# A change to a kernel

A Trainium2 kernel in raw Bass. Each change is traced through the code before it is run; then its result is given, and at the end why.

## The inputs

From the reference program:

~~~python
kernel_name = 'mk_gnn_ffn_d1_gnn_r8_0d09bc'
_drawn_inputs = setup_inputs
def setup_inputs(seed: int=0):
    np.random.seed(seed)
    _w = jnp.asarray
    def _rec_inputs():
        import jax
        import jax.numpy as jnp
        _gk = jax.random.key(seed)
        x = -0.000125 + 0.9999 * jax.random.normal(jax.random.fold_in(_gk, 1), (8192, 512), jnp.float32)
        src = jax.random.randint(jax.random.fold_in(_gk, 2), (131072,), 0, 8192, jnp.int32)
        dst = jax.random.randint(jax.random.fold_in(_gk, 3), (131072,), 0, 8192, jnp.int32)
        _o = jnp.argsort(dst, stable=True)
        src = src[_o]
        dst = dst[_o]
        edge_weight = jax.random.uniform(jax.random.fold_in(_gk, 12), (131072,), jnp.float32, 0.0, 0.999998)
        return (x, src, dst, edge_weight)
    x, src, dst, edge_weight = _rec_inputs()
    def _L0_gnn_setup():
        import jax, jax.numpy as jnp
        import numpy as np
        N_NODES = 8192
        N_EDGES = 65536
        FEAT_DIM = 512
        EMBED_DIM = 512
        key = jax.random.key(seed)
        k1, k2, k3, k4, k5 = jax.random.split(key, 5)
        x = jax.random.normal(k1, (N_NODES, FEAT_DIM), dtype=jnp.float32)
        limit = float(np.sqrt(6.0 / (EMBED_DIM + FEAT_DIM)))
        weight = jax.random.uniform(k2, (EMBED_DIM, FEAT_DIM), dtype=jnp.float32, minval=-limit, maxval=limit)
        row = jax.random.randint(k3, (N_EDGES,), 0, N_NODES, dtype=jnp.int64)
        col = jax.random.randint(k4, (N_EDGES,), 0, N_NODES, dtype=jnp.int64)
        vals = jax.random.uniform(k5, (N_EDGES,), dtype=jnp.float32)
        return {'x': x, 'weight': weight, 'row': row, 'col': col, 'vals': vals}
    _L0_gnn_all = _L0_gnn_setup()
    _L0_gnn_in = {k: v for k, v in _L0_gnn_all.items() if k in ('weight',)}
    del _L0_gnn_all
    def _L0_ffn_setup():
        import jax, jax.numpy as jnp
        import numpy as np
        MARK_AX = 0
        OP_MUL = 1
        OPCODE_BASE = 2
        ALU_LO, ALU_HI = (64, 80)
        AX_CARRY_LO, AX_CARRY_HI = (96, 112)
        OUTPUT_LO, OUTPUT_HI = (128, 144)
        NIB_A, NIB_B, RESULT, OP_START = (0, 1, 2, 3)
        GE_DIM = 160
        N_POS = 8
        N_LAYERS = 7
        OPCODE = 27
        def _decode_nibble(x16):
            return jnp.argmax(x16 > 0.5, axis=-1).astype(x16.dtype)
        key = jax.random.key(seed)
        k1, k2, k3 = jax.random.split(key, 3)
        x_bd = jax.random.uniform(k1, (4, 1024, 512), dtype=jnp.float32)
        W = jax.random.normal(k2, (N_LAYERS, GE_DIM, GE_DIM), dtype=jnp.float32) * 0.05
        b = jax.random.normal(k3, (N_LAYERS, GE_DIM), dtype=jnp.float32) * 0.01
        return {'x_bd': x_bd, 'W': W, 'b': b}
    _L0_ffn_all = _L0_ffn_setup()
    _L0_ffn_in = {k: v for k, v in _L0_ffn_all.items() if k in ('W', 'b')}
    del _L0_ffn_all
    return {'x': x, 'src': src, 'dst': dst, 'edge_weight': edge_weight, 'L0_gnn_weight': _L0_gnn_in['weight'], 'L0_ffn_W': _L0_ffn_in['W'], 'L0_ffn_b': _L0_ffn_in['b']}
def setup_inputs(seed=0):
    import zlib
    import numpy as np
    out = dict(_drawn_inputs(seed))
    spreads = {}
    factors = {}
    for name, (base, spread) in spreads.items():
        noise = np.random.default_rng([zlib.crc32(name.encode()), seed]).standard_normal(out[name].shape)
        drawn = base * np.exp(spread * noise) if base else spread * noise
        out[name] = jnp.asarray(drawn.astype(out[name].dtype))
    for name, factor in factors.items():
        out[name] = (out[name] * factor).astype(out[name].dtype)
    return out
~~~

## The kernel

This version passes the check below. Parts that the changes do not touch are left out, as marked.

~~~python
# ... lines 1 to 4 stand in the diff
I32 = mybir.dt.int32
I16 = mybir.dt.int16
BF16 = mybir.dt.bfloat16
ALU = mybir.AluOpType
ACT = mybir.ActivationFunctionType
AX_X = mybir.AxisListType.X
def gnn_ffn(nc, x, src, dst, edge_weight, gnn_w, ffn_w, ffn_b, out):
    P = 128
    N, D = x.shape
# ... lines 14 to 25 stand in the diff
    SR = 8
    AGG = 4
    BEHIND = 2
    TURN_SLOTS = 6
# ... lines 30 to 35 stand in the diff
    LH = L - 2
    NT = 4
    QUARTERS = 4
# ... lines 39 to 43 left out
    GS = 216
    PASSES = -(-SLOTS // GS)
    MARK_AX, OP_MUL, OPVAL = 0, 1, 2 + 27
    IN_A, IN_B, IN_OP, RESULT = 0, 1, 3 + 27, 2
# ... lines 48 to 54 stand in the diff
            if k > 7:
                yield "turn", k, 0
                for _ in range(TURN_SLOTS):
                    yield "rest", k, 0
                yield "turned", k, 0
            yield "flip", k, 0
            for j in reversed(range(min(k, 7) if k <= 7 else 7, k) if k > 7 else range(k)):
                yield "keys", k, j
                yield "weights", k, j
            if 7 < k < QB:
                yield "turn", k, 1
                for _ in range(TURN_SLOTS):
                    yield "rest", k, 1
                yield "turned", k, 1
                for j in reversed(range(7)):
                    yield "keys", k, j
                    yield "weights", k, j
        yield "index", 0, 0
        yield "source", 0, 0
        for what in ("maxima", "counts", "rows"):
            yield what + " summed", 0, 0
            for _ in range(TURN_SLOTS):
# ... lines 77 to 100 stand in the diff
            return ctx.enter_context(nc.sbuf_tensor(name, shape, dt))
        def sem(name):
            return ctx.enter_context(nc.semaphore(name))
        h_dram = nc.dram_tensor("h_rows", [N, D], F32, kind="Internal").ap()
        x1 = sb("x1", [P, T, D])
        EARLY = 2 * LH * 2 * GP + 4 * GP + 4 * 2 * GS
        AT_S = RING * D
# ... lines 108 to 116 stand in the diff
            def carve(n, dt=F32):
                at[0] += n
                assert at[0] <= end, (at[0], end)
                v = region[:, at[0] - n:at[0]]
                return v if dt == F32 else v.bitcast(dt)
            return carve
        carve = carver(0, AT_IOTA)
# ... lines 124 to 130 left out
        carve = carver(AT_EARLY, AT_IOTA)
        all_fwT = carve(2 * LH * 2 * GP)[0:GP, :]
        fwT = all_fwT.rearrange("p (h l e) -> p h l e", h=2, l=LH)
        all_fw_in = carve(4 * GP)[0:GP, :]
        fw_in = all_fw_in.rearrange("p (s e) -> p s e", s=2)
        act_f = carve(4 * 2 * GS)[0:GP, :].rearrange("p (b h n) -> p b h n", b=2, h=2)
# ... lines 137 to 145 stand in the diff
        swaps = [rest[:, i * NC // 2:(i + 1) * NC // 2].bitcast(I32) for i in range(2)]
        low_kept = rest[:, NC:NC + NC // 2]
# ... lines 148 to 157 stand in the diff
        hot = carve(NH * 2 * 16).rearrange("p (t s j) -> p t s j", t=NH, s=2)
        f_twice = carve(NH)
        f_both = carve(NH)
        f_both_i = carve(3 * NH, I32).rearrange("p (s t) -> p s t", s=3)
# ... lines 162 to 175 left out
        carve = carver(AT_IOTA, AT_DATA)
# ... lines 177 to 190 left out
        before = sb("before", [P, P])
        ones = sb("ones", [P, P])
# ... lines 193 to 196 left out
        top_f = sb("top_f", [P, NC // P])
        top_i = sb("top_i", [P, NC // P], I32)
        m_col = sb("m_col", [T, 1])
# ... lines 200 to 210 left out
        bias = sb("bias", [GP, 2, L - 1])
        fw_out = sb("fw_out", [GP, 2])
        b_out = sb("b_out", [1, 1])
# ... lines 214 to 234 stand in the diff
        s_sd, s_rstd = sem("x_deviations"), sem("x_deviations_inverted")
        s_tr, s_tev, s_mm, s_hev = sem("x_transposed"), sem("xT_ready"), sem("multiplied"), sem("h_evacuated")
        s_hst = [sem(f"h_stored{u}") for u in range(4)]
# ... lines 238 to 246 left out
        s_fz = sem("ffn_in_cleared")
# ... lines 248 to 271 left out
        def counters(eng, *names):
            found = [ctx.enter_context(eng.register(name)) for name in names]
            for register in found:
                eng.reg_mov(register, 0)
            return found
        def at_least(eng, semaphore, value):
            if not (isinstance(value, int) and value == 0):
                eng.wait_ge(semaphore, value)
        def not_below_zero(eng, loaded, wanted):
            for of, to in zip(loaded, wanted):
# ... lines 282 to 289 stand in the diff
            return (eng.snap(walk[k], min_val=g * T + 1 + first_t, max_val=g * T + 1 + last_t),
                    eng.snap(walk[k + 1], min_val=g * NC + 1 + i - last_t, max_val=g * NC + 1 + i - first_t))
# ... lines 292 to 298 stand in the diff
                    turns += 1
                steps += SORT_STEPS.get(what, 0)
                buffer ^= what == "weights"
            return steps, buffer
# ... lines 303 to 311 left out
            eng.tensor_tensor(picks, picks, wide(all_rstd, 3), ALU.mult)
            eng.tensor_tensor(nib, nib, wide(all_rstd, 64), ALU.mult).then_inc(s_norm, 1)
        @block.sync
# ... lines 315 to 321 stand in the diff
                             x[i * n * P:(i + 1) * n * P, :].rearrange("(t p) f -> p t f", p=P)).then_inc(s_x[i], 16)
            load_edges(0)
            sp.dma_start(w_load, gnn_w.rearrange("(k p) f -> p k f", p=P)).then_inc(s_w, 16)
            for i in range(LOADS):
                load_x(i)
            load_edges(1)
            for n in range(T):
                sp.wait_ge(s_hev, n + 1)
                sp.dma_start(h_dram[n * P:(n + 1) * P, :], h_out[:, n % 4, :]).then_inc(s_hst[n % 4], 16)
            def load_ffn():
                sp.wait_ge(s_fz, 4)
                for h in range(2):
                    sp.dma_start(fw_load[:, h, :, :], ffn_w[1:L - 1, h * GH:(h + 1) * GH, :].rearrange("l e d -> e l d")
                                 ).then_inc(s_fw, 16)
                with nc.allow_non_contiguous_dma(reason="columns of the first layer, and the biases: a few hundred words"):
# ... lines 337 to 340 left out
                    for h in range(2):
                        e = slice(h * GH, (h + 1) * GH)
                        sp.dma_start(bias[0:GH, h, :], ffn_b[0:L - 1, e].rearrange("l e -> e l")).then_inc(s_fb, 16)
                        sp.dma_start(fw_out[0:GH, h:h + 1], ffn_w[L - 1, RESULT:RESULT + 1, e].rearrange("a e -> e a")
                                     ).then_inc(s_fb, 16)
                    sp.dma_start(b_out[:, :], ffn_b[L - 1:L, RESULT:RESULT + 1]).then_inc(s_fb, 16)
            ends = counters(sp, *[f"chunk_end{k}" for k in range(AHEAD)])
            ended = counters(sp, "chunk_ended")
            def landed(c):
                sp.wait_ge(s_gat[c % RING], 16 * (c // RING + 1))
                sp.sem_inc(s_landed, 1)
            def free(c):
                g, i = divmod(c, NC)
# ... lines 354 to 360 stand in the diff
            for c in range(CH):
                landed(c)
                if c >= BEHIND:
# ... lines 364 to 368 left out
            def store_hots(h):
                for k in range(h * (QT // NH), (h + 1) * (QT // NH)):
                    t = slice(k * NH, (k + 1) * NH)
                    sp.wait_ge(s_hot, k + 1)
                    sp.dma_start(out_v[:, t, 0:late], x1[:, t, 0:late]).then_inc(s_out, 16)
# ... lines 374 to 382 left out
        def _(pool):
# ... lines 384 to 416 left out
        def _(act):
# ... lines 418 to 443 left out
            def x_deviations(b):
                act.wait_ge(s_sum, sums[0])
                act.activation(x_sd[:, b * LT:(b + 1) * LT], x_sq[:, b * LT:(b + 1) * LT], ACT.Sqrt, bias=eps[:, 0:1],
                               scale=1.0 / D).then_inc(s_sd, 1)
            def w_out(k):
                act.wait_ge(s_wtr, k + 1)
                act.activation(wT[:, k, :], bank(k), ACT.Copy).then_inc(s_wev, 1)
            def xT_out(n):
                act.wait_ge(s_tr, n + 1)
                if n >= 2:
                    act.wait_ge(s_mm, n - 1)
                act.activation(xT[:, n % 2, :, :].rearrange("p k n -> p (k n)"), bank(XT_BANK + n % 2), ACT.Copy
                               ).then_inc(s_tev, 1)
            def h_rows_out(n):
                act.wait_ge(s_mm, n + 1)
                if n % LT == 0:
                    act.wait_ge(s_rstd, n // LT + 1)
# ... lines 461 to 472 stand in the diff
                        x_sums(n)
                        yield
                    x_means(b)
                    yield
                    for n in range(b * LT, (b + 1) * LT):
# ... lines 478 to 488 left out
            some_statistics(LT)
            xT_out(0)
            some_statistics(LT + 2)
            for n in range(T):
# ... lines 493 to 506 stand in the diff
                act.activation(bank((u + 1) % AGG), x1[:, u % T, :], ACT.Copy).then_inc(s_seed, 1)
            ends = counters(act, *[f"tile_end{k}" for k in range(AHEAD)])
            ended = counters(act, "tile_ended")
# ... lines 510 to 531 stand in the diff
                    act.activation(neg_mean[:, :], all_sum[:, n:n + 1], ACT.Copy, scale=-1.0 / D).then_inc(s_ev, 1)
                    act.wait_ge(s_ev, 2 * n + 1)
                    act.activation(bank(LOW_BANK), x1[:, n, :], ACT.Square, bias=neg_mean[:, 0:1],
# ... lines 535 to 537 left out
            act.activation(all_sd[:, :], all_sq[:, :], ACT.Sqrt, bias=eps[:, 0:1], scale=1.0 / D).then_inc(s_alldev, 1)
            act.wait_ge(s_fwt, 1)
            for l in range(LH):
                for h in range(2):
                    last = act.activation(fwT[0:GH, h, l, :].rearrange("p (s e) -> p s e", s=2)[:, :, 0:GH],
# ... lines 543 to 547 left out
            layers, single = counters(act, "layers_wanted", "act_alone")
# ... lines 549 to 557 left out
            def layers_of_pass(between):
                for l in range(L - 1):
                    act.reg_add(layers, layers, 1)
                    for e in range(2):
                        act.wait_ge(s_fs[e], layers)
                        act.activation(act_f[:, l % 2, e, :], bank(2 * (l % 2) + e)[0:GP, 0:2 * GS], ACT.Relu,
                                       bias=bias[:, e, l:l + 1]).then_inc(s_fa[e], 1)
# ... lines 565 to 583 left out
        def _(dve):
            steps = [0]
            def step(ins):
                steps[0] += 1
                ins.then_inc(s_v, 1)
                dve.wait_ge(s_v, steps[0])
# ... lines 590 to 595 left out
            def sort_edges(g):
                done = turns = now = half = 0
                def pairs(a, j):
                    v = a.rearrange("p (b s d) -> p b s d", s=2, d=1 << (j if j < 7 else j - 7))
# ... lines 600 to 606 stand in the diff
                                          ALU.logical_shift_left, ALU.bitwise_or).then_inc(s_sort[g], 1)
                        dve.wait_ge(s_edge[g][1], 16)
                        dve.wait_ge(s_sort[g], 1)
                        dve.tensor_tensor(keys[0].bitcast(I32), keys[1].bitcast(I32), dst_i[g], ALU.bitwise_or
                                          ).then_inc(s_sort[g], 1)
                        dve.wait_ge(s_edge[g][2], 16)
                        done += 2
                    elif what == "flip":
                        a = keys[now]
                        dve.wait_ge(s_sort[g], done)
                        if k == 1:
                            v = a.rearrange("p (b q) -> p b q", q=4)[:, :, 2:4]
                            dve.tensor_scalar(v, v, -1.0, None, ALU.mult).then_inc(s_sort[g], 1)
# ... lines 620 to 623 left out
                        elif k == 7:
                            v = a.rearrange("p (b s q) -> p b s q", s=2, q=64)
                            dve.tensor_scalar(v[:, :, 0, :], v[:, :, 0, :], odd_sign[:, 0:1], None, ALU.mult)
                            dve.tensor_scalar(v[:, :, 1, :], v[:, :, 1, :], odd_sign[:, 1:2], None, ALU.mult
                                              ).then_inc(s_sort[g], 1)
                        else:
                            u = 1 << (k - 8)
                            v = a.rearrange("p (b q) -> p b q", q=min(4 * u, NC))[:, :, u:min(3 * u, NC)]
                            dve.tensor_scalar(v, v, -1.0, None, ALU.mult).then_inc(s_sort[g], 1)
                        done += 1
                        dve.wait_ge(s_sort[g], done)
                    elif what == "keys":
                        low, high = pairs(keys[now], j)
# ... lines 637 to 643 stand in the diff
                            dve.wait_ge(s_wgt_in[g], turns)
                        dve.wait_ge(s_sort[g], done)
                        dve.tensor_copy(kept, low_w).then_inc(s_sort[g], 1)
                        dve.wait_ge(s_sort[g], done + 1)
                        dve.tensor_tensor(to_low, low, high, ALU.min).then_inc(s_sort[g], 1)
                        done += 3
                    elif what == "weights":
                        dve.wait_ge(s_sort[g], done - 1)
                        dve.copy_predicated(low_w, swap, high_w).then_inc(s_sort[g], 1)
                        dve.wait_ge(s_sort[g], done)
                        dve.tensor_tensor(to_high, low, high, ALU.max).then_inc(s_sort[g], 1)
                        dve.wait_ge(s_sort[g], done + 1)
                        dve.copy_predicated(high_w, swap, kept).then_inc(s_sort[g], 1)
                        done += 3
                        now = 1 - now
# ... lines 659 to 672 stand in the diff
                                          ).then_inc(s_index, 1)
                    elif what == "source":
                        src_i = keys[1 - now].bitcast(I32)
                        step(dve.tensor_scalar(src_i, keys[now].bitcast(I32), KEY, N - 1,
                                               ALU.logical_shift_right, ALU.bitwise_and))
# ... lines 678 to 684 stand in the diff
                        dve.tensor_tensor(below.rearrange("p (b t) -> p b t", t=T),
                                          iota_p[:, 0:T].unsqueeze(1).to_broadcast([P, NC // P, T]),
                                          top_f[:, :].unsqueeze(2).to_broadcast([P, NC // P, T]), ALU.is_ge
                                          ).then_inc(s_fin[g], 1)
# ... lines 689 to 698 stand in the diff
                                          ).then_inc(s_fin[g], 1)
                    elif what == "rows":
# ... lines 701 to 712 stand in the diff
            inverted = [0]
            def invert(b):
# ... lines 715 to 748 stand in the diff
                dve.memset(cleared, 0.0)
            dve.memset(zero_row[:, :], 0.0)
# ... lines 751 to 866 left out
        def _(pe):
            pe.wait_ge(s_const, 4)
            pe.wait_ge(s_wc, KD)
            for k in range(KD):
                for j in range(KD):
                    last = pe.transpose(bank(k)[:, j * P:(j + 1) * P], w_load[:, j, k * P:(k + 1) * P], ident[:, :])
                last.then_inc(s_wtr, 1)
            def turn_x(n):
# ... lines 875 to 878 left out
                for k in range(KD):
                    last = pe.transpose(bank(XT_BANK + n % 2)[:, k * P:(k + 1) * P], x1[:, n, k * P:(k + 1) * P], ident[:, :])
                last.then_inc(s_tr, 1)
            def multiply(n):
# ... lines 883 to 887 left out
                for k in range(KD):
                    last = pe.matmul(bank(n % 4), xT[:, n % 2, k, :], wT[:, k, :], start=(k == 0), stop=(k == KD - 1))
                last.then_inc(s_mm, 1)
            def turn_edges(g, turn):
                steps, buffer = progress(turn)
                pe.wait_ge(s_sort[g], steps - 1)
                if turn or g:
                    pe.wait_ge(s_key_in[g if turn else g - 1], turn if turn else TURNS)
                for b in range(NC // P):
                    last = pe.transpose(bank(KEY_BANK)[:, b * P:(b + 1) * P], keys[buffer][:, b * P:(b + 1) * P], ident[:, :])
                last.then_inc(s_turn_k[g], 1)
                pe.wait_ge(s_sort[g], steps)
                if turn or g:
                    pe.wait_ge(s_wgt_in[g if turn else g - 1], turn if turn else TURNS)
                for b in range(NC // P):
                    last = pe.transpose(bank(WEIGHT_BANK)[:, b * P:(b + 1) * P], weight[g][:, b * P:(b + 1) * P], ident[:, :])
                last.then_inc(s_turn_w[g], 1)
            def turn_maxima(g):
                steps, buffer = progress(TURNS)
                pe.wait_ge(s_sort[g], steps)
                for b in range(NC // P):
                    last = pe.transpose(bank(KEY_BANK)[:, b * P:(b + 1) * P], keys[buffer][:, b * P:(b + 1) * P], ident[:, :])
                last.then_inc(s_stair[g], 1)
            def sum_counts(g):
# ... lines 912 to 941 stand in the diff
                if i == 0:
                    pe.wait_ge(s_tab, g + 1)
                if i % AHEAD == 0:
                    pe.reg_load(walk, stair[row_of(g), i:i + AHEAD, :].rearrange("p i w -> p (i w)"))
                not_below_zero(pe, walk[2 * (i % AHEAD):2 * (i % AHEAD) + 2], wanted)
                tile, chunk = placed(pe, walk, g, i)
                slot = g * NS + i
                pe.wait_ge(s_op, slot + 1)
                pe.wait_ge(s_landed, wanted[1])
                pe.wait_ge(s_seed, wanted[0])
# ... lines 952 to 974 stand in the diff
            for l in range(LH):
                for d in range(2):
                    for e in range(2):
                        o = l * D + d * G + e * GH
                        last = pe.transpose(psum[0:GH, o:o + GH], fw_load[:, e, l, d * GH:(d + 1) * GH],
                                            ident[0:GH, 0:GH])
            last.then_inc(s_fwt, 1)
# ... lines 982 to 984 left out
            layers, pass_no, single = counters(pe, "layers_done", "passes_done", "pe_alone")
# ... lines 986 to 992 left out
            def pack_tiles(h, g):
# ... lines 994 to 997 left out
                for i in range(NT):
                    last = pe.matmul(bank(5 + 2 * (g % 2))[0:5, i * P:(i + 1) * P], f_in[:, k * NT + i, :],
                                     slot_hot[:, g * NT + i, :], start=True, stop=True)
                last.then_inc(s_pk, 1)
            def spread_tiles(h, g):
# ... lines 1003 to 1005 left out
                for i in range(NT):
                    b = pe.snap(base[i], min_val=0, max_val=SLOTS)
                    last = pe.matmul(bank(6)[:, i * P:(i + 1) * P], ones_b[:, :], answer[:, bass.ds(b, P)],
                                     start=True, stop=True)
                last.then_inc(s_sp, 1)
            def one_pass(slots, between):
                for l in range(L - 1):
                    if l:
                        pe.reg_add(layers, layers, 1)
                    for e in range(2):
                        to = bank(2 * (l % 2) + e)[0:GP, 0:2 * GS]
                        rows = slice(e * GP, (e + 1) * GP)
                        if l == 0:
                            for s in range(2):
                                last = pe.matmul(to[:, s * GS:(s + 1) * GS], fw_in[:, s, rows], packed[:, slots],
                                                 start=True, stop=True)
                        else:
                            for d in range(2):
                                if e == 0:
                                    pe.wait_ge(s_fa[d], layers)
                                last = pe.matmul(to, fwT[:, d, l - 1, rows], act_f[:, (l - 1) % 2, d, :],
# ... lines 1027 to 1066 left out
def kernel(**inputs):
# ... lines 1068 to 1073 left out
    for name in _INS:
        a = _np.ascontiguousarray(inputs[name])
        arrays[f"in_{name}"] = a
        args.append(nc.dram_tensor(f"in_{name}", a.shape, _mybir.dt.from_np(a.dtype), kind="ExternalInput").ap())
    args.append(nc.dram_tensor("out_0", inputs["x"].shape, _mybir.dt.float32, kind="ExternalOutput").ap())
# ... lines 1079 to 1081 left out
~~~

## The check

Each version is built for the chip and then run in the instruction-level simulator with its race detector on. The run must end, and the outputs must be finite and agree with the reference within bounds. A version can fail by a data race, a semaphore race, a deadlock, NaN or inf, wrong values, a read of memory that it has not written, or a refusal by the build. The simulator fills memory that was never written with NaN and refuses most reads of bytes that still belong to an earlier tile.

## Change 1, to the kernel above

~~~diff
--- before.py
+++ after.py
@@ -1,4 +1,5 @@
 from contextlib import ExitStack
+from itertools import chain, islice
 import concourse.bass as bass
 from concourse import mybir
 F32 = mybir.dt.float32
@@ -14,12 +15,12 @@
     E = src.shape[0]
     T = N // P
     KD = D // P
-    HALVES = 2
-    NC = E // (P * HALVES)
+    PARTS = 4
+    NC = E // (P * PARTS)
     NS = NC + T - 1
     NSP = NC + T
     AHEAD = 8
-    CH = HALVES * NC
+    CH = PARTS * NC
     KEY = 13
     QB = (NC * P).bit_length() - 1
     RING = 8
@@ -30,6 +31,7 @@
     FFN_AT = 16
     LOADS = 16
     LT = T // LOADS
+    LAST_STEPS = 12
     L, G = ffn_w.shape[0], ffn_w.shape[1]
     GH = G // 2
     GP = 96
@@ -48,7 +50,7 @@
     NIB0, OUT0 = 64, 128
     EPS = 1e-5
     MAGIC = float(3 << 22)
-    assert N == 1 << KEY and 1 << QB == NC * P and NC == D and T == 64
+    assert N == 1 << KEY and 1 << QB == NC * P and NC + T < D and T == 64 and 32 * PARTS <= P
     def sort_slots():
         yield "pack", 0, 0
         for k in range(1, QB + 1):
@@ -77,24 +79,47 @@
                 yield "rest", 0, 0
             yield what, 0, 0
     TURNS = 2 * (QB - 7) - 1
-    assert sum(what == "turn" for what, _, _ in sort_slots()) == TURNS
+    SORT_SLOTS = list(sort_slots())
+    ON_TENSOR = ("turn", "maxima summed", "counts summed", "rows summed")
+    assert sum(what == "turn" for what, _, _ in SORT_SLOTS) == TURNS
     def plan():
-        pack, flip, key_step, weight_step, turn, turned, tile = 9.0, 0.4, 1.05, 1.0, 1.3, 2.7, 3.75
-        vector, tensor, n, behind, inverts, b = 3.0, 24.0, 0, [], [], 0
-        for what, _, _ in sort_slots():
-            vector += {"pack": pack, "flip": flip, "keys": key_step, "weights": weight_step}.get(what, 0.0)
-            if what == "turn":
-                while n < T - 1 and tensor + tile / 2 < vector:
-                    tensor, n = tensor + tile, n + 1
-                behind.append(n)
-                vector = tensor = max(vector, tensor)
-                vector, tensor = vector + turned, tensor + turn
-            inverts.append(0)
-            while b < LOADS and (vector > 24.0 + (b * LT + 1) * tile or what == "turn" and b <= n // LT):
-                inverts[-1], b = inverts[-1] + 1, b + 1
+        vector_times = {"pack": 6.0, "flip": 0.3, "keys": 0.6, "weights": 0.85, "turned": 1.9, "maxima": 2.5,
+                        "counts": 2.0, "rows": 2.0, "index": 0.4, "source": 0.8}
+        turn, tile, start = 0.9, 3.75, 24.0
+        vector, tensor, n, behind, inverts, b = 3.0, start, 0, [], [], 0
+        end = start + T * tile + turn * (TURNS + 3)
+        head, is_open = 0, False
+        for g in range(2):
+            for at, (what, _, _) in enumerate(SORT_SLOTS):
+                if g and vector > end - 12.0 and not is_open:
+                    head = at
+                    break
+                if what in ON_TENSOR:
+                    while n < T - 1 and tensor + tile / 2 < vector:
+                        tensor, n = tensor + tile, n + 1
+                    behind.append((n, g, what))
+                    vector = tensor = max(vector, tensor)
+                    vector, tensor = vector + turn, tensor + turn
+                    is_open = True
+                elif what != "rest":
+                    is_open = False
+                vector += vector_times.get(what, 0.0)
+                inverts.append(0)
+                while b < LOADS and (vector > start + (b * LT + 1) * tile or what in ON_TENSOR and b <= n // LT):
+                    inverts[-1], b = inverts[-1] + 1, b + 1
         inverts[-1] += LOADS - b
-        return behind, inverts
-    TURN_TILE, INVERTS = plan()
+        return behind, inverts, head
+    BEHIND_TILE, INVERTS, HEAD = plan()
+    HEAD_TURNS = sum(what == "turn" for what, _, _ in SORT_SLOTS[:HEAD])
+    def slots_with_steps(g):
+        left = SORT_SLOTS[HEAD if g == 0 else 0:] if g + 1 < PARTS else []
+        share = {"keys": 1.0, "weights": 1.0, "turned": 1.2, "flip": 0.4, "rest": 0.5}
+        room = (NS - LAST_STEPS) / max(1.0, sum(share.get(what, 0.7) for what, _, _ in left))
+        found, at = [0] * NS, 0.0
+        for what, _, _ in left:
+            found[int(at * room)] += 1
+            at += share.get(what, 0.7)
+        return found
     ctx = ExitStack()
     with ctx:
         def sb(name, shape, dt=F32):
@@ -108,9 +133,9 @@
         AT_EARLY = AT_S + SR * P
         AT_IOTA = AT_EARLY + EARLY
         AT_DATA = AT_IOTA + N // 2
-        AT_SORT = AT_DATA + HALVES * 3 * NC
+        AT_SORT = AT_DATA + PARTS * 3 * NC
         AT_TAB = AT_SORT + 3 * NC + NC // 2
-        REGION = AT_TAB + 2 * NSP
+        REGION = AT_TAB + 2 * NSP + NC + T
         region = sb("region", [P, REGION])
         def carver(start, end):
             at = [start]
@@ -137,9 +162,9 @@
         fw_load = act_f.rearrange("p b h n -> p (b h n)")[0:GH, 0:2 * LH * G].rearrange("p (h l d) -> p h l d", h=2, l=LH)
         iota_n = region[:, AT_IOTA:AT_DATA].bitcast(I16)
         carve = carver(AT_DATA, AT_SORT)
-        dst_i = [carve(NC, I32) for _ in range(HALVES)]
-        src_f = [carve(NC) for _ in range(HALVES)]
-        weight = [carve(NC) for _ in range(HALVES)]
+        dst_i = [carve(NC, I32) for _ in range(PARTS)]
+        src_f = [carve(NC) for _ in range(PARTS)]
+        weight = [carve(NC) for _ in range(PARTS)]
         carve = carver(AT_SORT, AT_TAB)
         keys = [carve(NC), carve(NC)]
         rest = carve(NC + NC // 2)
@@ -148,10 +173,9 @@
         below = low_kept
         over = rest[0:T, 0:NSP]
         carve = carver(AT_TAB, REGION)
-        tables = carve(2 * NSP).bitcast(I32)
-        stair = tables.rearrange("p (i w) -> p i w", w=2)
-        chunk_end = tables[:, 0:NC]
-        tile_end = tables[:, NC:NC + T]
+        stair = carve(2 * NSP).bitcast(I32).rearrange("p (i w) -> p i w", w=2)
+        chunk_end = carve(NC).bitcast(I32)
+        tile_end = carve(T).bitcast(I32)
         carve = carver(0, AT_EARLY)
         slot_hot = carve(QT * P).rearrange("p (t n) -> p t n", t=QT)
         nib = carve(QT * 64).rearrange("p (t j) -> p t j", t=QT)
@@ -214,21 +238,24 @@
         psum = ctx.enter_context(nc.psum_tensor("psum", [P, 8 * D], F32))
         def bank(i, n=1):
             return psum[:, i * D:(i + n) * D]
-        XT_BANK, LOW_BANK, COUNT_BANK, KEY_BANK, WEIGHT_BANK = 4, 4, 5, 6, 7
+        XT_BANK, LOW_BANK, KEY_BANK, WEIGHT_BANK = 4, 4, 6, 7
+        turned_keys = bank(KEY_BANK)[:, 0:NC]
+        turned_weights = bank(WEIGHT_BANK)[:, 0:NC]
+        counted = bank(WEIGHT_BANK)[:, NC:NC + T + 1]
         s_w = sem("w_loaded")
-        s_edge = [[sem(f"{what}_loaded{g}") for what in ("src", "dst", "weight")] for g in range(HALVES)]
+        s_edge = [[sem(f"{what}_loaded{g}") for what in ("src", "dst", "weight")] for g in range(PARTS)]
         s_x = [sem(f"x_loaded{i}") for i in range(LOADS)]
         s_const = sem("constants")
         s_v = sem("vector_steps")
-        s_sort = [sem(f"sort_steps{g}") for g in range(HALVES)]
-        s_turn_k = [sem(f"keys_turned_psum{g}") for g in range(HALVES)]
-        s_turn_w = [sem(f"weights_turned_psum{g}") for g in range(HALVES)]
-        s_key_in = [sem(f"keys_turned{g}") for g in range(HALVES)]
-        s_wgt_in = [sem(f"weights_turned{g}") for g in range(HALVES)]
-        s_index = sem("half_indexed")
-        s_fin = [sem(f"staircase_steps{g}") for g in range(HALVES)]
-        s_stair = [sem(f"staircase_sums{g}") for g in range(HALVES)]
-        s_tab = sem("half_tabled")
+        s_sort = [sem(f"sort_steps{g}") for g in range(PARTS)]
+        s_turn_k = [sem(f"keys_turned_psum{g}") for g in range(PARTS)]
+        s_turn_w = [sem(f"weights_turned_psum{g}") for g in range(PARTS)]
+        s_key_in = [sem(f"keys_turned{g}") for g in range(PARTS)]
+        s_wgt_in = [sem(f"weights_turned{g}") for g in range(PARTS)]
+        s_index = sem("parts_indexed")
+        s_fin = [sem(f"staircase_steps{g}") for g in range(PARTS)]
+        s_stair = [sem(f"staircase_sums{g}") for g in range(PARTS)]
+        s_tab = sem("parts_tabled")
         s_sum, s_wmean, s_wc = sem("row_sums"), sem("w_means"), sem("w_centred")
         s_wtr, s_wev = sem("w_transposed"), sem("w_evacuated")
         s_mean = sem("x_means_known")
@@ -282,8 +309,6 @@
                 eng.reg_alu(to, of, 0, ALU.max)
         def row_of(g):
             return slice(32 * g, 32 * g + 1)
-        def ends_of(g):
-            return slice(64 + 32 * g, 65 + 32 * g)
         def placed(eng, walk, g, i):
             first_t, last_t = max(0, i - NC + 1), min(T - 1, i)
             k = 2 * (i % AHEAD)
@@ -292,7 +317,7 @@
         SORT_STEPS = {"pack": 2, "flip": 1, "keys": 3, "weights": 3}
         def progress(turn):
             steps = turns = buffer = 0
-            for what, _, _ in sort_slots():
+            for what, _, _ in SORT_SLOTS:
                 if what == "turn":
                     if turns == turn:
                         break
@@ -315,7 +340,7 @@
         def _(sp):
             def load_edges(g):
                 for to, given, done_by in zip((src_f[g].bitcast(I32), dst_i[g], weight[g]), (src, dst, edge_weight), s_edge[g]):
-                    sp.dma_start(to, given.rearrange("(g p t) -> g p t", g=HALVES, p=P)[g]).then_inc(done_by, 16)
+                    sp.dma_start(to, given.rearrange("(g p t) -> g p t", g=PARTS, p=P)[g]).then_inc(done_by, 16)
             def load_x(i):
                 n = T // LOADS
                 sp.dma_start(x1[:, i * n:(i + 1) * n, :],
@@ -354,7 +379,7 @@
                 if i == 0:
                     sp.wait_ge(s_tab, g + 1)
                 if i % AHEAD == 0:
-                    sp.reg_load(ends, chunk_end[ends_of(g), i:i + AHEAD])
+                    sp.reg_load(ends, chunk_end[row_of(g), i:i + AHEAD])
                 not_below_zero(sp, ends[i % AHEAD:i % AHEAD + 1], ended)
                 sp.wait_ge(s_done, ended[0])
                 sp.sem_inc(s_free, 1)
@@ -461,12 +486,19 @@
                 if n >= 4:
                     act.wait_ge(s_hst[n % 4], 16 * (n // 4))
                 act.activation(h_out[:, n % 4, :], bank(n % 4), ACT.Copy, scale=x_rstd[:, n:n + 1]).then_inc(s_hev, 1)
-            def turn_out(turn):
+            turned_out = [0, 0]
+            def turn_out(g):
+                turn = turned_out[g]
+                turned_out[g] += 1
                 buffer = progress(turn)[1]
-                act.wait_ge(s_turn_k[0], turn + 1)
-                act.activation(keys[buffer], bank(KEY_BANK), ACT.Copy).then_inc(s_key_in[0], 1)
-                act.wait_ge(s_turn_w[0], turn + 1)
-                act.activation(weight[0], bank(WEIGHT_BANK), ACT.Copy).then_inc(s_wgt_in[0], 1)
+                act.wait_ge(s_turn_k[g], turn + 1)
+                act.activation(keys[buffer], turned_keys, ACT.Copy).then_inc(s_key_in[g], 1)
+                act.wait_ge(s_turn_w[g], turn + 1)
+                act.activation(weight[g], turned_weights, ACT.Copy).then_inc(s_wgt_in[g], 1)
+            def turns_out(n):
+                for tile, g, what in BEHIND_TILE:
+                    if tile == n and what == "turn":
+                        turn_out(g)
             def statistics():
                 for b in range(LOADS):
                     for n in range(b * LT, (b + 1) * LT):
@@ -493,14 +525,10 @@
                 if n:
                     xT_out(n)
                     h_rows_out(n - 1)
-                    for turn in range(TURNS):
-                        if TURN_TILE[turn] == n - 1:
-                            turn_out(turn)
+                    turns_out(n - 1)
                 some_statistics(3)
             h_rows_out(T - 1)
-            for turn in range(TURNS):
-                if TURN_TILE[turn] == T - 1:
-                    turn_out(turn)
+            turns_out(T - 1)
             def seed(u):
                 if u >= AGG:
                     act.wait_ge(s_agg, u - AGG + 1)
@@ -510,22 +538,22 @@
             act.wait_ge(s_hev, T)
             for u in range(AGG):
                 seed(u)
-            for u in range(HALVES * T):
+            for u in range(PARTS * T):
                 g, n = divmod(u, T)
                 if n == 0:
                     act.wait_ge(s_tab, g + 1)
                 if n % AHEAD == 0:
-                    act.reg_load(ends, tile_end[ends_of(g), n:n + AHEAD])
+                    act.reg_load(ends, tile_end[row_of(g), n:n + AHEAD])
                 not_below_zero(act, ends[n % AHEAD:n % AHEAD + 1], ended)
                 act.wait_ge(s_const, 7)
                 act.wait_ge(s_done, ended[0])
-                if g < HALVES - 1:
+                if g < PARTS - 1:
                     act.activation(x1[:, n, :], bank((u + 1) % AGG), ACT.Copy).then_inc(s_agg, 1)
                 else:
                     act.activation(x1[:, n, :], bank((u + 1) % AGG), ACT.Copy, accum_out=all_sum[:, n:n + 1]).then_inc(s_agg, 1)
-                if u + AGG < HALVES * T:
+                if u + AGG < PARTS * T:
                     seed(u + AGG)
-                if g == HALVES - 1:
+                if g == PARTS - 1:
                     act.wait_ge(s_agg, u + 1)
                     if n:
                         act.wait_ge(s_ev, 2 * n)
@@ -600,7 +628,7 @@
                     return v[:, :, 0, :], v[:, :, 1, :]
                 def single(a, j):
                     return a.rearrange("p (b d) -> p b d", d=1 << (j if j < 7 else j - 7))
-                for what, k, j in sort_slots():
+                for what, k, j in SORT_SLOTS:
                     if what == "pack":
                         dve.wait_ge(s_edge[g][0], 16)
                         dve.tensor_scalar(keys[1].bitcast(I32), src_f[g].bitcast(I32), KEY, 0x3C000000,
@@ -637,7 +665,7 @@
                         to_low, to_high = pairs(keys[1 - now], j)
                         low_w, high_w = pairs(weight[g], j)
                         swap = single(swaps[half], j)
-                        kept = single(low_kept if g == 0 else bank(LOW_BANK)[:, 0:NC // 2], j)
+                        kept = single(low_kept, j)
                         dve.wait_ge(s_sort[g], done - 1)
                         dve.tensor_tensor(swap, low, high, ALU.is_gt).then_inc(s_sort[g], 1)
                         if turns:
@@ -659,14 +687,12 @@
                         half = 1 - half
                     elif what == "turned":
                         turns += 1
-                        if g == 0:
-                            dve.wait_ge(s_key_in[g], turns)
-                        else:
+                        if turns > (TURNS, HEAD_TURNS, 0, 0)[g]:
                             dve.wait_ge(s_turn_k[g], turns)
-                            dve.tensor_copy(keys[now], bank(KEY_BANK)).then_inc(s_key_in[g], 1)
+                            dve.tensor_copy(keys[now], turned_keys).then_inc(s_key_in[g], 1)
                             dve.wait_ge(s_turn_w[g], turns)
-                            dve.tensor_copy(weight[g], bank(WEIGHT_BANK)).then_inc(s_wgt_in[g], 1)
-                            dve.wait_ge(s_key_in[g], turns)
+                            dve.tensor_copy(weight[g], turned_weights).then_inc(s_wgt_in[g], 1)
+                        dve.wait_ge(s_key_in[g], turns)
                     elif what == "index":
                         dve.wait_ge(s_sort[g], done)
                         dve.tensor_scalar(dst_i[g], keys[now].bitcast(I32), N - 1, None, ALU.bitwise_and
@@ -678,7 +704,7 @@
                         dve.tensor_copy(src_f[g], src_i).then_inc(s_fin[g], 1)
                     elif what == "maxima":
                         dve.wait_ge(s_stair[g], 1)
-                        step(dve.tensor_reduce(top_f[:, :], bank(KEY_BANK).rearrange("p (b n) -> p b n", n=P), AX_X, ALU.max))
+                        step(dve.tensor_reduce(top_f[:, :], turned_keys.rearrange("p (b n) -> p b n", n=P), AX_X, ALU.max))
                         step(dve.tensor_scalar(top_i[:, :], top_f[:, :].bitcast(I32), KEY + 7, T - 1,
                                                ALU.logical_shift_right, ALU.bitwise_and))
                         step(dve.tensor_copy(top_f[:, :], top_i[:, :]))
@@ -689,10 +715,10 @@
                     elif what == "counts":
                         dve.wait_ge(s_const, 7)
                         dve.wait_ge(s_stair[g], 2)
-                        step(dve.tensor_scalar(m_col[:, :], bank(COUNT_BANK)[0:T, T:T + 1], float(NC - 1), None, ALU.min))
+                        step(dve.tensor_scalar(m_col[:, :], counted[0:T, T:T + 1], float(NC - 1), None, ALU.min))
                         step(dve.tensor_tensor(last_col[:, :], m_col[:, :], part_f[0:T, :], ALU.add))
-                        r = ends_of(g)
-                        dve.scalar_tensor_tensor(tile_end[r, :], bank(COUNT_BANK)[r, 0:T], float(NC - 1),
+                        r = row_of(g)
+                        dve.scalar_tensor_tensor(tile_end[r, :], counted[r, 0:T], float(NC - 1),
                                                  iota_n[r, g * NS + 1:g * NS + 1 + T], ALU.min, ALU.add)
                         dve.tensor_scalar(over, iota_n[0:T, 0:NSP], last_col[:, 0:1], None, ALU.is_gt)
                         dve.tensor_scalar(keys[1 - now][0:T, :], iota_n[0:T, 0:NC], m_col[:, 0:1], None, ALU.is_ge
@@ -701,12 +727,12 @@
                         dve.wait_ge(s_stair[g], 3)
                         r = row_of(g)
                         to_1 = g * NC + 1
-                        for cols, summed in ((slice(0, NC), bank(KEY_BANK)[r, :]), (slice(NC, NSP), bank(COUNT_BANK)[r, 0:T])):
+                        for cols, summed in ((slice(0, NC), turned_keys[r, :]), (slice(NC, NSP), counted[r, 0:T])):
                             dve.tensor_scalar(stair[r, cols, 0], summed, float(g * T + 1), None, ALU.add)
                             dve.scalar_tensor_tensor(stair[r, cols, 1], summed, -1.0,
                                                      iota_n[r, to_1 + cols.start:to_1 + cols.stop], ALU.mult, ALU.add)
-                        r = ends_of(g)
-                        dve.scalar_tensor_tensor(chunk_end[r, :], bank(WEIGHT_BANK)[r, :], float(g * NS + 1),
+                        r = row_of(g)
+                        dve.scalar_tensor_tensor(chunk_end[r, :], turned_weights[r, :], float(g * NS + 1),
                                                  iota_n[r, 0:NC], ALU.add, ALU.add).then_inc(s_tab, 1)
                         dve.wait_ge(s_tab, g + 1)
                     yield what
@@ -715,34 +741,36 @@
                 dve.wait_ge(s_sd, b + 1)
                 dve.reciprocal(x_rstd[:, b * LT:(b + 1) * LT], x_sd[:, b * LT:(b + 1) * LT]).then_inc(s_rstd, 1)
                 inverted[0] += 1
-            for what, ready in zip(sort_edges(0), INVERTS):
+            second = sort_edges(1)
+            for what, ready in zip(chain(sort_edges(0), islice(second, HEAD)), INVERTS):
                 for _ in range(ready):
                     invert(inverted[0])
-            walk = counters(dve, *[f"dve_stair{k}" for k in range(2 * AHEAD)])
+            walk = counters(dve, *[f"dve_tile{k}" for k in range(AHEAD)])
             def build(g, i):
                 if i % AHEAD == 0:
-                    dve.reg_load(walk, stair[row_of(g), i:i + AHEAD, :].rearrange("p i w -> p (i w)"))
-                tile, chunk = placed(dve, walk, g, i)
+                    dve.reg_load(walk, stair[row_of(g), i:i + AHEAD, 0])
+                first_t, last_t = max(0, i - NC + 1), min(T - 1, i)
+                tile = dve.snap(walk[i % AHEAD], min_val=g * T + 1 + first_t, max_val=g * T + 1 + last_t)
+                chunk = i + (g * T + 1) - tile
                 slot = g * NS + i
                 if slot >= SR:
                     dve.wait_ge(s_done, slot + 1 - SR)
                 dve.scalar_tensor_tensor(spread[:, slot % SR, :], iota_n[:, bass.ds((tile - (g * T + 1)) * P, P)],
-                                         src_f[g][:, bass.ds(chunk - (g * NC + 1), 1)],
-                                         weight[g][:, bass.ds(chunk - (g * NC + 1), 1)].to_broadcast([P, P]),
+                                         src_f[g][:, bass.ds(chunk, 1)],
+                                         weight[g][:, bass.ds(chunk, 1)].to_broadcast([P, P]),
                                          ALU.is_equal, ALU.mult).then_inc(s_op, 1)
-            second = sort_edges(1)
-            for i in range(NS):
-                build(0, i)
-                next(second, None)
-                if i == SR:
-                    for u in range(4):
-                        dve.wait_ge(s_hst[u], 16 * (T // 4))
-                    for cleared in (all_fwT, all_fw_in, bias.rearrange("p h l -> p (h l)"), fw_out[:, :]):
-                        dve.memset(cleared, 0.0).then_inc(s_fz, 1)
-            for _ in second:
-                pass
-            for i in range(NS):
-                build(1, i)
+            dve.wait_ge(s_mm, T)
+            for g in range(PARTS):
+                following = second if g == 0 else sort_edges(g + 1)
+                for i, slots in enumerate(slots_with_steps(g)):
+                    build(g, i)
+                    for _ in range(slots):
+                        next(following)
+                    if g == 0 and i == SR:
+                        for u in range(4):
+                            dve.wait_ge(s_hst[u], 16 * (T // 4))
+                        for cleared in (all_fwT, all_fw_in, bias.rearrange("p h l -> p (h l)"), fw_out[:, :]):
+                            dve.memset(cleared, 0.0).then_inc(s_fz, 1)
             go, = counters(dve, "dve_live")
             dve.wait_ge(s_ev, 2 * T)
             for cleared in (packed, answer):
@@ -912,30 +940,38 @@
                 pe.wait_ge(s_fin[g], 2)
                 blocks = NC // P
                 for b in range(blocks):
-                    pe.matmul(bank(COUNT_BANK)[:, 0:T], ones[:, :], below[:, b * T:(b + 1) * T],
+                    pe.matmul(counted[:, 0:T], ones[:, :], below[:, b * T:(b + 1) * T],
                               start=(b == 0), stop=(b == blocks - 1))
                 for b in range(blocks):
-                    last = pe.matmul(bank(COUNT_BANK)[0:T, T:T + 1], below[:, b * T:(b + 1) * T], ones[:, 0:1],
+                    last = pe.matmul(counted[0:T, T:T + 1], below[:, b * T:(b + 1) * T], ones[:, 0:1],
                                      start=(b == 0), stop=(b == blocks - 1))
                 last.then_inc(s_stair[g], 1)
             def sum_rows(g):
                 buffer = progress(TURNS)[1]
                 pe.wait_ge(s_fin[g], 3)
-                pe.matmul(bank(KEY_BANK)[0:T, :], ones[0:T, 0:T], over[:, 0:NC], start=True, stop=True)
-                pe.matmul(bank(COUNT_BANK)[0:T, 0:T], ones[0:T, 0:T], over[:, NC:NSP], start=True, stop=True)
-                pe.matmul(bank(WEIGHT_BANK)[:, :], ones[0:T - 1, :], keys[1 - buffer][0:T - 1, :],
+                pe.matmul(turned_keys, ones[0:T, :], over[:, 0:NC], start=True, stop=True)
+                pe.matmul(counted[:, 0:T], ones[0:T, :], over[:, NC:NSP], start=True, stop=True)
+                pe.matmul(turned_weights, ones[0:T - 1, :], keys[1 - buffer][0:T - 1, :],
                           start=True, stop=True).then_inc(s_stair[g], 1)
+            turned = [0] * PARTS
+            def of_sort(g, what):
+                if what == "turn":
+                    turn_edges(g, turned[g])
+                    turned[g] += 1
+                elif what == "maxima summed":
+                    turn_maxima(g)
+                elif what == "counts summed":
+                    sum_counts(g)
+                elif what == "rows summed":
+                    sum_rows(g)
             turn_x(0)
             for n in range(T):
                 if n + 1 < T:
                     turn_x(n + 1)
                 multiply(n)
-                for turn in range(TURNS):
-                    if TURN_TILE[turn] == n:
-                        turn_edges(0, turn)
-            turn_maxima(0)
-            sum_counts(0)
-            sum_rows(0)
+                for tile, g, what in BEHIND_TILE:
+                    if tile == n:
+                        of_sort(g, what)
             walk = counters(pe, *[f"pe_stair{k}" for k in range(2 * AHEAD)])
             wanted = counters(pe, "tile_wanted", "chunk_wanted")
             def add_step(g, i):
@@ -952,23 +988,13 @@
                 pe.matmul(psum[:, bass.ds(tile % AGG * D, D)], spread[:, slot % SR, :],
                           region[:, bass.ds(chunk % RING * D, D)],
                           start=False, stop=True, skip_group_check=True).then_inc(s_done, 1)
-            turns = 0
-            second = sort_slots()
-            for i in range(NS):
-                add_step(0, i)
-                what = next(second, ("", 0, 0))[0]
-                if what == "turn":
-                    turn_edges(1, turns)
-                    turns += 1
-                elif what == "maxima summed":
-                    turn_maxima(1)
-                elif what == "counts summed":
-                    sum_counts(1)
-                elif what == "rows summed":
-                    sum_rows(1)
-            assert turns == TURNS and next(second, None) is None
-            for i in range(NS):
-                add_step(1, i)
+            for g in range(PARTS):
+                following = islice(SORT_SLOTS, HEAD if g == 0 else 0, None)
+                for i, slots in enumerate(slots_with_steps(g)):
+                    add_step(g, i)
+                    for what, _, _ in islice(following, slots):
+                        of_sort(g + 1, what)
+            assert turned == [TURNS] * PARTS
             go, = counters(pe, "pe_live")
             pe.wait_ge(s_x1, 1)
             pe.wait_ge(s_fw, 32)
~~~

### Trace

1. Hunks in order.
- Import `chain`, `islice`. `HALVES = 2` becomes `PARTS = 4`, so NC goes 512 → 256, NS 575 → 319, NSP 576 → 320, QB 16 → 15. `LAST_STEPS` is new and the assert changes.
- `plan()` now returns `BEHIND_TILE`, `INVERTS` and `HEAD`. `slots_with_steps` is new.
- Region sizes change: three data arrays per part, `stair`, `chunk_end` and `tile_end` carved apart.
- COUNT_BANK goes; `counted` is columns 256 to 320 of bank 7, `turned_keys` and `turned_weights` are columns 0 to 255 of banks 6 and 7.
- Edge, sort, turn, fin and stair semaphores are now made for each of the `PARTS`.
- `ends_of` goes; all tables use `row_of(g)`.
- sync: `load_edges` views the edges as PARTS groups; `chunk_end` uses `row_of`.
- ACT: `turn_out(g)`, `turns_out(n)`, loops over PARTS.
- DVE: `kept` is always `low_kept`; the "turned" branch, maxima, counts and rows use the new views; the build loop is rewritten, with `dve.wait_ge(s_mm, T)`.
- PE: `of_sort`, sums over 128 rows, loops over PARTS.

2. Space. The data area is 4·3·256 = 3072 words, as 2·3·512 was. The sort area falls from 1792 to 896 words and the tables from 1152 to 960. The region shrinks, so space is no concern.

3. Aliases inside `rest` (384 words). The swaps take 0 to 255 and `low_kept` takes 256 to 383. `below` needs 2·64 = 128 words, which fits. `over` takes 320 and covers `below`; it is written in "counts" after `dve.wait_ge(s_stair[g], 2)`, when PE has read `below`. The next part's swaps come after "rows", which has waited for `s_stair[g]` at 3.

4. Could `counted` in bank 7 collide with the weights? `sum_counts` waits for `s_fin[g]` at 2. DVE gets there only past "keys" steps that ran `dve.wait_ge(s_wgt_in[g], turns)`, so the last evacuation is over. The column group and the single-column group run one after the other. `sum_rows` waits for `s_fin` at 3, after DVE's reads of `counted`. `turn_edges(g+1, 0)` waits on `s_sort[g+1]`, whose increments follow DVE's wait on `s_tab`. These semaphores close it.

5. Table rows are 0, 32, 64 and 96. `ones[:, :]` and `ones[0:T, :]` give 128 output rows, so row 96 of `counted` and `turned_keys` is written. Largest iota index: 3·256 + 1 + 320 = 1089, under 8192.

6. The plan, run by hand. Vector starts at 3.0; pack gives 9.0; k = 1 to 7 adds 2.1 + 28·1.45, giving 51.7. Tensor reaches 50.25 at n = 7, so the first turn is behind tile 7. Later turns fall behind 8, 11, 12, 15, 17, and so on, up to 43 for the fifteenth; the three sums fall behind 47, 48 and 49. Part 0 ends at about 236. `end` is 24 + 240 + 16.2 = 280.2, so the head breaks past 268.2. Part 1's first turn would come at about 285, so HEAD_TURNS is 0 and phase one holds no turn of part 1.

7. Can DVE's `invert(b)` block while PE waits at a turn? `invert` waits on `s_sd`, set by ACT's statistics, whose full step list is partly left out. At the turns `b <= n // LT` supplies what `h_rows_out(n)` needs. Timed inverts come close to tile 4b + 1 less a lag, which is about six tiles for b = 12, where the next turn is at tile 43. No printed line shows a cycle.

8. Phase two slots. `found[int(at * room)]` stays below NS − LAST_STEPS = 307, so all remaining slots are placed, and PE and DVE use the same list. At position i, PE does `add_step(g, i)` and then the slots; DVE does `build(g, i)` and then the same slots. A "turned" on DVE waits for a PE turn at the same or an earlier position, whose build is already issued. The interleaving holds.

9. Build indexing. `chunk = i + (g*T+1) - tile` equals the old chunk minus `g*NC + 1`. For i = 0 it is 0; for i = 318 the tile offset is 63 and the chunk 255, within 256 columns. The stair load at i = 312 ends at 320 = NSP. Whether the builder accepts a register load with step 2, or an integer minus a register value, the Trainium skill does not say; no printed line refuses it.

10. Inputs of the new parts: who loads parts 2 and 3? "pack" begins `dve.wait_ge(s_edge[g][0], 16)` and goes on to wait for `s_edge[g][1]` and `s_edge[g][2]`. Those semaphores rise only in `load_edges(g)`, through `.then_inc(done_by, 16)`. The printed sync code calls `load_edges(0)` before the weight load and `load_edges(1)` after the `load_x` loop. The next line is `for n in range(T):`. The diff rewrites the body of `load_edges` but neither call, and adds none.

11. Could a left-out line make the calls for 2 and 3? Left-out lines are the same in both versions. Before the change `s_edge`, `src_f`, `dst_i` and `weight` had two entries, so an unconditional use of index 2 would fail in the version that passes. A hidden loop over HALVES is no help either, since that name is gone. The loads of parts 2 and 3 are therefore absent.

12. Follow it. For g = 0 the DVE interleaves `second` = part 1, whose edges are loaded, so part 0's steps can run. For g = 1, `following = sort_edges(2)`, and its first slot falls at i = 0. After `build(1, 0)`, `next(following)` issues the wait for `s_edge[2][0]` at 16. That semaphore stays at 0, and DVE stops there for good.

13. The others then stall. PE does `add_step(1, 0)`, then reaches part 2's first turn, or `pe.wait_ge(s_op, slot + 1)` for slot 320, and waits. `s_done` stops, so sync's `free` and ACT's `act.wait_ge(s_done, ended[0])` wait too. Nothing unloaded is read, because DVE never passes the wait; NaN and an unwritten read are not reached.

14. Weighing. The missing loads of parts 2 and 3 stop the kernel on every schedule, early in part 1's accumulation. Ahead of that point the builder's treatment of the strided register load and the reversed subtraction stays open. The forecast is a hang at DVE's wait on `s_edge[2][0]`.

Verdict before the run: it deadlocks (chance of passing: 3 in 100).

### Result

The version deadlocked.

~~~text
DeadlockException: Deadlock detected!
simulate(): machine quiescent with 8 timeline(s) still parked — deadlock:
  The program has branches, so an instruction said to be still to come may never run.
  Core 0: DVE is stuck at I-26830 (TensorScalarPtr, kernel.py:634): src_loaded2 (Sem107) is 0 and must be >= 16. Nothing found on this core adds to it.
  Core 0: ACT is stuck at I-10987 (Activation, kernel.py:551): steps_summed (Sem188) is 320 and must be >= 323. PE I-68636 (Matmult, kernel.py:988) would add 1, but comes 3 instructions after I-68619, where PE is stuck; 955 more instructions would add to it.
  Core 0: PE is stuck at I-68619 (EventSemaphore, just before kernel.py:988): spreads_ready (Sem187) is 320 and must be >= 321. DVE I-26841 (TensorScalarPtr, kernel.py:758) would add 1, but comes 10 instructions after I-26830, where DVE is stuck; 955 more instructions would add to it.
  Core 0: SP is stuck at I-1560 (EventSemaphore): steps_summed (Sem188) is 320 and must be >= 321. PE I-68636 (Matmult, kernel.py:988) would add 1, but comes 3 instructions after I-68619, where PE is stuck; 955 more instructions would add to it.
  Core 0: PL is stuck at I-6573 (RegisterMove, just before kernel.py:430): slots_free (Sem186) is 257 and must be >= 258. SP I-1560 (EventSemaphore) would add 1, but SP is stuck at it; 764 more instructions would add to it.
~~~

## Trying a fix

Steps 10 to 12 found this fault: `src_loaded2`, `s_edge[2][0]`, is 0 where DVE's pack needs 16, and nothing adds to it. The DMAs for parts 2 and 3 are missing. A repair must call `load_edges` for every part; the existing call is the natural place.

~~~diff
--- before.py
+++ after.py
@@ -350,5 +350,6 @@
             for i in range(LOADS):
                 load_x(i)
-            load_edges(1)
+            for g in range(1, PARTS):
+                load_edges(g)
             for n in range(T):
                 sp.wait_ge(s_hev, n + 1)
~~~

Every part then has its three loads, each into its own columns with its own semaphore, so each pack can start. The loads wait for nothing, and the data area has room for four parts. The risk is in parts 2 and 3, which never ran: their table rows 64 and 96, reuse of banks 6 and 7, and the left-out Pool lines. Stair rows differ per part and the printed waits order the reuse, so a pass is expected. Chance of passing: 87 in 100.

The patched version passed the check.

The run confirms that the two missing part loads were the cause and that parts 2 and 3 then pass in the simulator, though the patched version was not run on a chip. The patch cures the fault, because each part's data arrives with its increments. It adds no wait and gives up no part of the change.

## Why change 1 failed

The rule comes from the code: a part's "pack" can get through only when its own edge loads have landed, and `load_edges(g)` alone raises the semaphores of `s_edge[g]`. So the number of parts loaded has to equal `PARTS`. Before the change `HALVES = 2` made the two written calls complete.

A chip would hang too (not run): the debugging page of the Trainium skill lists unsatisfiable semaphore waits as a cause of kernel hangs.

The trace in hindsight. The forecast was right, and by the true cause. Steps 10 and 12 decided it: two calls for four parts, and the stop after `build(1, 0)`. Of the two waits that step 13 offers for PE, the run shows the one for slot 320.

Step 3 is false where `over` "covers `below`": `over` spans columns 0 to 319 and `below` 256 to 383, so it overlaps only the first 64 of 128 columns. Step 5 is false in "Largest iota index": 1089 is the exclusive slice end of the table reads, whose last index is 1088, and the builds read `iota_n` up to 63·128 + 127 = 8191, which is still inside its 8192 columns. Neither affects the cause.

The first run settles step 9's builder doubt, since the program was built and passed part 0, and step 7's, since phase one finished. Step 7 rested on left-out statistics lines, and step 11 inferred what left-out lines could hold. The pass of the patched version bears out the rest of steps 3 to 5 for parts 2 and 3 as well: their reuse of the banks and their table rows brought no second fault.

To carry over. When a change raises the number of parts that a kernel's data is split into, check that the calls which start the parts' loads together cover the new count, and that each per-part semaphore waited on has an increment for each index.
